# A change to a kernel

A Trainium2 kernel in raw Bass. Each change is traced through the code before it is run; then its result is given, and at the end why.

## The inputs

From the reference program:

~~~python
kernel_name = 'mk_adaln_attn_ffn_d1_seqx_r8_93ae92'
~~~

The reference program's inputs, by name, type and shape:

~~~text
x: float32 [128, 32, 128]
itok_B_0_2: int32 [128]
itok_B_0_63: int32 [128]
L0_cond_W1: float32 [128, 32]
L0_cond_b1: float32 [32]
L0_cond_v: float32 [32]
L0_attn_W_kv_down: float32 [128, 128]
L0_attn_W_k_up: float32 [128, 128]
L0_attn_W_v_up: float32 [128, 128]
L0_attn_W_q: float32 [128, 128]
L0_attn_W_q_rope: float32 [128, 32]
L0_attn_W_k_rope: float32 [128, 32]
L0_attn_W_o: float32 [128, 128]
L0_cond2_W: float32 [64, 128, 128]
L0_cond2_b: float32 [64, 128]
L0_ffn_gate_w: float32 [64, 128]
L0_ffn_gate_bias: float32 [64]
L0_ffn_We_gate: float32 [64, 128, 64]
L0_ffn_We_up: float32 [64, 128, 64]
L0_ffn_We_down: float32 [64, 64, 128]
L0_ffn_Ws_gate: float32 [128, 64]
L0_ffn_Ws_up: float32 [128, 64]
L0_ffn_Ws_down: float32 [64, 128]
~~~

## The kernel

This version passes the check below. Parts that the changes do not touch are left out, as marked.

~~~python
import numpy as np
import concourse.bass as bass
from concourse import mybir
from concourse.alu_op_type import AluOpType as ALU
from contextlib import ExitStack
F32 = mybir.dt.float32
F32R = mybir.dt.float32r
I32 = mybir.dt.int32
ACT = mybir.ActivationFunctionType
AX = mybir.AxisListType.X
P = 128
D = 128
SEQ = 32
NSEQ = 128
HEADS, HD = 16, 8
ROPE = 32
TOK = 512
NBLK = NSEQ * SEQ // TOK
TILES = TOK // P
SPT = P // SEQ
SPB = TOK // SEQ
CATS = 64
E, F = 64, 64
GROUPS, PER_GROUP, TOP_GROUPS, TOP_K = 8, 8, 4, 8
ROUTE_SCALE = 2.5
NPAIR = E // 2
UNITS = NPAIR + 1
ATT_SCALE = 1.0 / float(np.sqrt(HD + ROPE))
MASKED = -1.0e30
HG = 4
NG = HEADS // HG
VC = HD + 1
# ... lines 33 to 66 left out
def adaln_attention_moe(nc, x_tok, x_feat, prompt, cats, cond_w, cond_b, weights, consts, gate_bias,
                        we_gate, we_up, we_down, ws_gu, ws_down, out):
    ctx = ExitStack()
    with ctx:
        def sb(name, shape, dt=F32):
            return ctx.enter_context(nc.sbuf_tensor(name, shape, dt))
        def sem(name):
            return ctx.enter_context(nc.semaphore(name))
        w = sb("w", [P, W_TOTAL])
        c = sb("c", [P, C_TOTAL])
        W = {n: w[:, a:a + k] for n, (a, k) in W_COLS.items()}
        C = {n: c[:, a:a + k] for n, (a, k) in C_COLS.items()}
        with ExitStack() as early:
            def sb_early(name, shape):
# ... lines 81 to 93 stand in the diff
        k_w, v_w = sb("k_w", [P, D]), sb("v_w", [P, D])
        rope_w = sb("rope_w", [P, P])
        vrep = sb("vrep", [P, TILES, SEQ])
        gbias = sb("gbias", [P, E])
        cat_row = sb("cat_row", [CATS, NSEQ], I32)
        cat_bias = sb("cat_bias", [P, NSEQ])
        xf = sb("xf", [P, TOK])
        s_t = sb("s_t", [P, NG, TILES * HG * SEQ])
        small = sb("small", [P, 16])
        h_feat = sb("h_feat", [P, TOK])
        q_sb = sb("q_sb", [P, TOK])
        k_blk = sb("k_blk", [P, HG, TOK])
        wcat = k_blk[:, :, :].rearrange("p a b -> p (a b)").rearrange("p (s h) -> p s h", h=D)
        v_blk = sb("v_blk", [P, TILES, SPT, NG, HG * VC])
        pt_sb = sb("pt_sb", [P, 2, NG * P])
        rot = pt_sb[0:2 * ROPE]
        rope_sum = sb("rope_sum", [2 * ROPE, TOK])
        k_rope = sb("k_rope", [ROPE, TOK])
# ... lines 112 to 116 left out
        x2_next = sb("x2_next", [P, TOK])
        c2_tok = att[:, :, :, :].rearrange("p t h d -> p (t h d)")
        c2 = sb("c2", [P, TOK])
        score = sb("score", [P, TILES, E])
        biased = sb("biased", [P, TILES, E])
        rt = sb("rt", [P, 3, TILES * E])
        best = sb("best", [P, TILES, 8])
        cw = sb("cw", [P, TILES, E])
# ... lines 125 to 133 stand in the diff
        xt_in = [x_early[:, 4, :], x_early[:, 5, :]] + [xf[:, :]] * (NBLK - 2)
        q_first = x_early[:, 0:NG, :]
        wcat_first = wd_raw[:, NPAIR - SPB:NPAIR, :]
# ... lines 137 to 143 stand in the diff
        onehot = c2[0:CATS, D:D + NSEQ]
        cw_dram = nc.dram_tensor("cw_scratch", [E, NSEQ * SEQ], F32).ap()
        banks = ctx.enter_context(nc.psum_tensor("banks", [P, 8, 512], F32))
        A0, A1, A2, G0, G1, U0, U1, Y = [banks[:, i, :] for i in range(8)]
        G, U = [G0, G1], [U0, U1]
        first_scores = [A2, A1, G0, G1]
        first_bank = [Y, A1]
        S = {}
        for name in """cond_in consts_in proj_in prompt_in cats_in x_in0 x_in1 x_in2 xt_in0 xt_in1 xt_in blank pt_blank
                vrep_ready onehot_ready pool_chain pool_spread
                ws_in split_hi split_lo setup fold_ps folded cat_ps cat_read hidden_ps tanh_done score_ps pool_sub pool_exp
                pool_prob pooled_ps pooled_ready
                cwb_ps pick_ready res_in krope_in krope_ready wcat_in cw_stored y_free cwb_in0 cwb_in1 cwb_in2 cwb_in3
                q_ps rope_ps k_ps k_again_ps q_ready rot_ready rope_summed k_ready v_ps v_ready rope_score_ps rope_mask_ready
                score_tile_ps score_read biased_tile sub_tile prob_tile probT_ps probT_ready av_ps att_ready attT_ps attT_ready
                wo_ps x2_ready c2tok_ps c2tok_ready c2_ps c2_ready gate_ps tanh_gate score_ready biased_ready cw_ready cwT_ps cwT_ready
# ... lines 160 to 183 stand in the diff
            return A0 if p == LENT else U[0] if p == NPAIR else G[p % 2]
        def up_bank(p):
            return A2 if p == LENT else U[p % 2]
        def wait(eng, name, value):
            if not (isinstance(value, int) and value <= 0):
                eng.wait_ge(S[name], value)
# ... lines 190 to 196 stand in the diff
        ROUTE_FULL = {22: [0], 23: [2], 24: [4], 25: [6, 7], 26: [9], 27: [11], 28: [13], 29: [15]}
        ROUTE_HALF = {23: 1, 24: 3, 25: 5, 26: 8, 27: 10, 28: 12, 29: 14}
        WARM_BLANK = 8
        WARM = {12: 1, 13: 1, 14: 1, 15: 1}
        def half_tile(i):
            k, m = divmod(i, 3)
# ... lines 203 to 208 stand in the diff
            cond = W_COLS["kvT"][0]
            sp.dma_start(w[:, 0:cond], weights[:, 0:cond]).then_inc(S["cond_in"], 16)
            sp.dma_start(xf_in[0], x_feat[:, bass.ts(0, TOK)]).then_inc(S["x_in0"], 16)
            sp.dma_start(pt_i, prompt).then_inc(S["prompt_in"], 16)
            sp.dma_start(w[:, cond:], weights[:, cond:]).then_inc(S["proj_in"], 16)
            sp.dma_start(xt_in[0].rearrange("p (t d) -> p t d", d=D), x_tok[:, 0:TILES, :]).then_inc(S["xt_in0"], 16)
            for i in range(1, 4):
                sp.dma_start(xf_in[i], x_feat[:, bass.ts(i, TOK)]).then_inc(S["x_in1"], 16)
# ... lines 217 to 226 stand in the diff
            kinds = []
            def attention_loads(p, blk):
                if p == 0:
                    wait(sp, "x2_ready", blk)
                    if blk >= 2:
                        sp.wait_ge(S["pooled_ps"], blk + 1)
                    sp.sem_inc(S["load_turn"], 1)
                    sp.dma_start(xf[:, :], x_feat[:, bass.ds(blk * TOK, TOK)]).then_inc(S["res_in"], 16)
                elif p == 7 and blk >= 2:
                    sp.wait_ge(S["rope_summed"], blk + 1)
                    sp.dma_start(k_rope[:, :], rope_sum[ROPE:2 * ROPE, :]).then_inc(S["krope_in"], 16)
                elif p in range(9, 13):
                    if p == 9:
                        kinds.clear()
                    for s in range(4 * (p - 9), 4 * (p - 9) + 4):
                        kinds.append(sp.value_load(cat_row[0:1, bass.ds(blk * SPB + s, 1)], min_val=0, max_val=CATS - 1))
                elif p in range(13, 17):
                    if p == 13 and not opening(blk):
                        sp.wait_ge(S["score_tile_ps"], blk * TILES + TILES)
                    for s in range(4 * (p - 13), 4 * (p - 13) + 4):
                        sp.dma_start((wcat_first if opening(blk) else wcat)[:, s, :], cond_w[bass.ds(kinds[s] * D, D), :]).then_inc(S["wcat_in"], 16)
                elif p == 21 and 0 < blk < NBLK - 1:
                    sp.wait_ge(S["x2_ready"], blk + 1)
                    sp.sem_inc(S["load_turn"], 1)
# ... lines 251 to 265 stand in the diff
                for step, blk in steps_in(p, following, last):
                    attention_loads(step, blk)
                if p < NPAIR and (prev or p >= 2):
                    if not prev and 2 + NCW <= p < 4 + NCW:
                        sp.wait_ge(S["hid_ready"], p - NCW + 1)
                    else:
                        sp.wait_ge(S["weighted"], b * NPAIR + (NPAIR + p - NCW + 1))
                    if p == (0 if prev else 2):
                        sp.sem_inc(S["load_turn"], 1)
                        sp.wait_ge(S["c2tok_ps"], b + 1)
                        sp.wait_ge(S["cw_stored"], (b + 1) * 32)
# ... lines 277 to 289 stand in the diff
        def _(act):
            def turned_probs(t, blk):
                act.wait_ge(S["probT_ps"], blk * TILES + t + 1)
                if t >= 2:
                    act.wait_ge(S["av_ps"], blk * TILES + t - 1)
                nc.scalar.copy(pt_sb[:, t % 2, :], ((U[0], A1)[t % 2] if opening(blk) else A1)[:, :]).then_inc(S["probT_ready"], 1)
# ... lines 296 to 300 left out
            def pooled_out(i):
# ... lines 302 to 306 left out
                nc.scalar.copy(h_feat[:, :], (A0 if i == 0 else G[1] if i == 1 else A1)[:, :]).then_inc(S["pooled_ready"], 1)
            def attention_step(p, blk):
                if 1 <= p < 5:
                    if p == 1:
# ... lines 311 to 314 left out
                        else:
                            last = nc.scalar.copy(q_sb[:, :], A2[:, :])
# ... lines 317 to 319 left out
                elif 5 <= p < 9:
# ... lines 321 to 323 left out
                    for r in range(HG):
                        src = A0[32 * s:32 * s + 32, :].rearrange("p (t c r d) -> p t c r d", t=TILES, c=NG, r=HG)
                        dst = v_blk[32 * r:32 * r + 32, :, s, :, r * VC:r * VC + HD]
                        last = nc.scalar.copy(dst, src[:, :, :, r, :])
# ... lines 328 to 336 left out
                elif p == EXPS:
                    for t in range(TILES):
# ... lines 339 to 341 left out
                        if t == 2 and not opening(blk):
                            rounded(blk - 1, p - AHEAD)
                elif 12 <= p < 16 and not opening(blk):
                    turned_probs(p - 12, blk)
                elif p == 17:
                    act.wait_ge(S["attT_ps"], blk + 1)
                    nc.scalar.copy((y if opening(blk) else att_feat)[:, :], A1[:, :]).then_inc(S["attT_ready"], 1)
                elif p == 19:
                    act.wait_ge(S["c2tok_ps"], blk + 1)
                    nc.scalar.copy(c2_tok, A1[:, :]).then_inc(S["c2tok_ready"], 1)
# ... lines 352 to 361 left out
                elif p == CWT:
                    act.wait_ge(S["cwT_ps"], blk + 1)
                    wait(act, "cw_stored", blk * 32)
                    nc.scalar.copy(cw_feat[:, :], (Y if opening(blk) else A0)[:, 0:TOK // 2]).then_inc(S["cwT_ready"], 1)
                elif p == CWT + 1:
                    dst = cw_dram[:, bass.ds(blk * TOK, TOK)].rearrange("e (u two n) -> e u two n", two=2, n=P)
                    act.wait_ge(S["cwT_ready"], blk + 1)
                    for i in range(2):
                        act.dma_start(dst[:, :, i, :], cw_feat[E * i:E * i + E, :].rearrange("e (u n) -> e u n", n=P))\
                            .then_inc(S["cw_stored"], 16)
            def round_input(blk, par):
                if not opening(blk):
                    act.wait_ge(S["gate_done"], (blk - 1) * UNITS + 1)
                act.wait_ge(S["c2_ready"], blk + 1)
# ... lines 376 to 382 stand in the diff
                    act.wait_ge(S["ws_in"], 32)
                    nc.scalar.copy(wg_hi[:, NPAIR, :], wg_raw[:, NPAIR, :])
                    nc.scalar.copy(wd_hi[0:F, NPAIR, :], wd_raw[0:F, NPAIR, :]).then_inc(S["split_hi"], 1)
            act.dma_start(c[:, :], consts).then_inc(S["consts_in"], 16)
            act.sem_inc(S["y_free"], 16)
            act.wait_ge(S["blank"], 1)
            nc.scalar.activation(small[:, :], small[:, :], ACT.Tanh).then_inc(S["blank"], 1)
            def pool_hidden(g):
                act.wait_ge(S["hidden_ps"], g + 1)
                n = P * (POOLED[g][1] - POOLED[g][0])
                nc.scalar.activation(pool_act[g][:, 0:n], (A0, G[0], U[1])[g][:, 0:n], ACT.Tanh, bias=W["b1"])\
                    .then_inc(S["tanh_done"], 1)
            def pool_exp(g):
                act.wait_ge(S["pool_sub"], g + 1)
                part = pool_p[:, TILES * POOLED[g][0]:TILES * POOLED[g][1], :]
                nc.scalar.activation(part, part, ACT.Exp).then_inc(S["pool_exp"], 1)
# ... lines 399 to 404 stand in the diff
            nc.scalar.copy(k_w[:, :], A2[:, 0:D])
            nc.scalar.copy(v_w[:, :], A2[:, D:2 * D])
            for i in range(2):
                nc.scalar.copy(rope_w[:, 2 * ROPE * i:2 * ROPE * i + ROPE], W["qr"][:, bass.ts(i, ROPE)])
                last = nc.scalar.copy(rope_w[:, 2 * ROPE * i + ROPE:2 * ROPE * (i + 1)],
                                      A2[:, 2 * D + ROPE * i:2 * D + ROPE * (i + 1)])
# ... lines 411 to 421 stand in the diff
                    split(2)
                    split(3)
                elif p == 17:
                    act.wait_ge(S["cat_ps"], 1)
                    nc.scalar.copy(cat_bias[:, :], Y[:, P:2 * P]).then_inc(S["cat_read"], 1)
                    split(4)
                    split(5)
                elif p == 18:
                    pooled_out(1)
                elif p == 19:
                    split(6)
# ... lines 433 to 435 left out
                elif p == 21:
                    split(7)
            attention_step(1, 1)
            for i in range(8, BEFORE_UNITS):
                split(i)
# ... lines 441 to 467 stand in the diff
                    elif prev:
                        rounded(b - 1, UNITS - 1)
                for step, blk in steps:
                    attention_step(step, blk)
                    if step == ROUND:
# ... lines 473 to 475 left out
                if p == Y_STORED and prev:
                    act.wait_ge(S["y_ready"], b + 1)
                    act.dma_start(out[:, bass.ds(b * TOK - TOK, TOK)], y[:, :]).then_inc(S["y_free"], 16)
                if not prev and p in SPLITS:
                    split(SPLITS[p])
                if p == X2_MOVED:
                    act.wait_ge(S["y_free"], b * 16 + 16)
                    nc.scalar.copy(y[:, :], x2_next[:, :]).then_inc(S["x2_moved"], 1)
            pipeline(unit)
            rounded(NBLK - 1, UNITS - 1)
            act.wait_ge(S["y_ready"], NBLK + 1)
            act.dma_start(out[:, bass.ts(NBLK - 1, TOK)], y[:, :]).then_inc(S["y_free"], 16)
        @block.gpsimd
        def _(pool):
# ... lines 490 to 492 left out
            def attention_step(p, blk):
                if 6 <= p < 10:
                    t = p - 6
                    pool.wait_ge(S["biased_tile"], blk * TILES + t + 1)
                    s = s_t[:, t, :].rearrange("p (h k) -> p h k", k=SEQ)
                    nc.gpsimd.tensor_sub(s, s, head_max[:, t, :].unsqueeze(2).to_broadcast([P, TILES * HG, SEQ]))\
                        .then_inc(S["sub_tile"], 1)
                elif p == 20:
                    pool.wait_ge(S["score_ready"], blk + 1)
                    nc.gpsimd.tensor_add(biased[:, :, :], score[:, :, :],
                                         gbias[:, :].unsqueeze(1).to_broadcast([P, TILES, E])).then_inc(S["biased_ready"], 1)
            def split(i):
                pool.wait_ge(S["split_hi"], i + 1)
                if i < NSPLIT:
                    hi, lo, raw = half_tile(i)
                    nc.gpsimd.tensor_sub(lo, raw, hi.bitcast(F32)).then_inc(S["split_lo"], 1)
                else:
                    nc.gpsimd.tensor_sub(wg_lo[:, NPAIR, :], wg_raw[:, NPAIR, :], wg_hi[:, NPAIR, :].bitcast(F32))
                    nc.gpsimd.tensor_sub(wd_lo[0:F, NPAIR, :], wd_raw[0:F, NPAIR, :],
                                         wd_hi[0:F, NPAIR, :].bitcast(F32)).then_inc(S["split_lo"], 1)
# ... lines 513 to 520 left out
            pool.wait_ge(S["consts_in"], 16)
            for u in range(2):
                for i in range(2):
                    pair = C["ident"][:, E * i + 2 * u:E * i + 2 * u + 2].unsqueeze(1).to_broadcast([P, F, 2])
                    last = nc.gpsimd.tensor_copy(pick[:, u, i, :].rearrange("p (f two) -> p f two", two=2), pair)
# ... lines 526 to 538 stand in the diff
                split(i)
# ... lines 540 to 550 stand in the diff
            pipeline(unit)
        @block.vector
        def _(dve):
            steps = [0]
            def chain(ins, blk):
                steps[0] += 1
                ins.then_inc(S["dve_chain"], 1)
                dve.wait_ge(S["dve_chain"], blk * CHAIN + steps[0])
# ... lines 559 to 568 left out
            def after_chain(blk):
                dve.wait_ge(S["dve_chain"], blk * CHAIN + steps[0])
# ... lines 571 to 573 left out
            def attention_step(p, blk):
                if p == 0:
                    steps[0] = 0
# ... lines 577 to 622 left out
                elif p == 20:
                    dve.wait_ge(S["c2_ps"], blk + 1)
                    nc.vector.tensor_add(c2[:, :].rearrange("p (s t) -> p s t", t=SEQ),
                                         A0[:, :].rearrange("p (s t) -> p s t", t=SEQ),
                                         cat_bias[:, bass.ds(blk * SPB, SPB)].unsqueeze(2).to_broadcast([P, SPB, SEQ]))\
                        .then_inc(S["c2_ready"], 1)
                elif p in ROUTE_FULL:
                    for step in ROUTE_FULL[p]:
                        routing(step, blk)
# ... lines 632 to 650 left out
            def routing(step, blk):
# ... lines 652 to 691 left out
                elif step == 15:
# ... lines 693 to 697 left out
                    assert steps[0] == CHAIN, steps[0]
                    return
                steps[0] += 1
                last.then_inc(S["dve_chain"], 1)
                if step + 1 in (6, 8, 11, 12):
# ... lines 703 to 708 left out
            kind, is_kind, target = stats[:, 0, :], [stats[:, 1 + k, :] for k in range(2)], stats[:, 3, :]
            count = [stats[:, 4 + k, :] for k in range(2)]
            largest, row_sum = stats[:, 6, :], stats[:, 7, :]
# ... lines 712 to 715 left out
            def select(first, last):
                n = TILES * (last - first)
                return nc.vector.tensor_tensor(
                    sel[:, TILES * first:TILES * last, :], C["side"].unsqueeze(1).to_broadcast([P, n, SEQ]),
                    target[:, TILES * first:TILES * last].unsqueeze(2).to_broadcast([P, n, SEQ]), ALU.is_equal)
            def pool_scores(g):
                n = SEQ * TILES * (POOLED[g][1] - POOLED[g][0])
                part = tiles_of(pool_p, g)
                dve.wait_ge(S["score_ps"], g + 1)
                setup(nc.vector.scalar_tensor_tensor(
                    part, tiles_of(sel, g), MASKED, (A1, U[0], U[0])[g][:, 0:n].rearrange("p (n l) -> p n l", l=SEQ),
                    ALU.mult, ALU.add))
                setup(nc.vector.tensor_reduce(tiles_of(largest, g), part, AX, ALU.max))
                nc.vector.tensor_sub(part, part, over_row(largest, g)).then_inc(S["pool_sub"], 1)
# ... lines 730 to 737 left out
            def spread_part(i, s):
# ... lines 739 to 741 left out
                nc.vector.transpose(pool_pt[rows, :, s, :], pool_p[rows, bass.ts(i, TILES), :]).then_inc(S["pool_spread"], 1)
            def spread(i):
                for s in range(SPT):
                    spread_part(i, s)
            nc.vector.memset(small[:, :], 0.0).then_inc(S["blank"], 1)
            dve.sem_inc(S["weighted"], NPAIR)
# ... lines 748 to 760 left out
            pool_scores(0)
# ... lines 762 to 774 left out
            for p in range(UNITS):
                attention_half_step(p, 0)
                attention_step(p, 0)
                if p == 5:
                    pool_scores(1)
# ... lines 780 to 783 left out
                elif p == 18:
                    pool_scores(2)
# ... lines 786 to 792 left out
            attention_step(0, 1)
            attention_step(5, 1)
            def total(blk):
                dve.wait_ge(S["down_done"], blk * UNITS + UNITS)
                dve.wait_ge(S["x2_moved"], blk + 1)
                nc.vector.tensor_add(y[:, :], Y[:, :], y[:, :]).then_inc(S["y_ready"], 1)
# ... lines 799 to 807 stand in the diff
                dve.wait_ge(S["silu_done"], b * UNITS + p + 1)
# ... lines 809 to 815 stand in the diff
                if p < NPAIR:
                    dve.wait_ge(S["up_done"], b * NPAIR + p + 1)
# ... lines 818 to 841 stand in the diff
                    attention_step(step, blk)
                    if step == LOW:
                        rest_of_input(blk, 1 - par)
            gate_up(0)
            gate_up(1)
# ... lines 847 to 849 left out
        def _(pe):
            def mm(dst, lhsT, rhs, **k):
                k.setdefault("start", True)
                k.setdefault("stop", True)
                return nc.tensor.matmul(dst, lhsT, rhs, **k)
# ... lines 855 to 865 left out
            def value_products(blk):
                pe.wait_ge(S["rot_ready"], blk + 1)
                for t in range(TILES):
                    last = mm(A0[:, bass.ts(t, P)], h_feat[:, bass.ts(t, P)], v_w[:, :])
                last.then_inc(S["v_ps"], 1)
            def attention_step(p, blk):
# ... lines 872 to 876 left out
                elif p == 5:
# ... lines 878 to 884 left out
                    for s in range(SPB):
                        t, r = divmod(s, SPT)
                        last = mm(A2[32 * r:32 * r + 32, bass.ts(t, SEQ)], rope_sum[0:ROPE, bass.ts(s, SEQ)],
                                  k_rope[:, bass.ts(s, SEQ)])
                    last.then_inc(S["rope_score_ps"], 1)
                elif p == 6 and opening(blk):
# ... lines 891 to 893 left out
                    for t in range(TILES):
                        for g in range(NG):
                            for r in range(SPT):
                                tok = bass.ts(t * SPT + r, SEQ)
                                last = mm(first_scores[t][32 * r:32 * r + 32, bass.ts(g, P)], q_first[:, g, tok], k_blk[:, :, tok])
                        last.then_inc(S["score_tile_ps"], 1)
                elif p in (6, 8) and not opening(blk):
                    pair = (p - 6, p - 5)
                    if p == 6:
                        pe.wait_ge(S["rope_mask_ready"], blk + 1)
                        pe.wait_ge(S["k_ready"], blk * HG + HG)
                        if blk == 1:
                            pe.wait_ge(S["hid_ready"], 2)
                    else:
                        pe.wait_ge(S["score_read"], blk * NG + 2)
                    for s in range(SPB):
                        t, r = divmod(s, SPT)
                        for g in pair:
                            rows = slice(32 * g, 32 * g + 32)
                            last = mm((A2, A1)[g % 2][32 * r:32 * r + 32, bass.ts(t, P)], q_sb[rows, bass.ts(s, SEQ)],
                                      k_blk[rows, :, bass.ts(s, SEQ)], tile_position=(32 * g, 32 * r))
                    last.then_inc(S["score_tile_ps"], 2)
                if 12 <= p < 16:
# ... lines 917 to 926 left out
                    for g in range(NG):
                        probs = s_t[:, t, bass.ts(g, P)] if opening(blk) else s_t[:, g, bass.ts(t, P)]
                        last = nc.tensor.transpose(((U[0], A1)[t % 2] if opening(blk) else A1)[:, bass.ts(g, P)], probs, C["ident"])
                    last.then_inc(S["probT_ps"], 1)
                if 13 <= p < 17:
                    t = p - 13
                    pe.wait_ge(S["probT_ready"], blk * TILES + t + 1)
                    if t == 0:
                        if opening(blk):
                            pe.wait_ge(S["v_ready"], TILES)
                        else:
                            pe.wait_ge(S["weighted"], blk * NPAIR + LENT + 1)
                    elif t == 1 and opening(blk):
                        pe.wait_ge(S["biased_tile"], 1)
                    elif t == 1:
                        pe.wait_ge(S["hid_ready"], (blk - 1) * UNITS + LENT + 1)
                    elif t >= 2:
                        pe.wait_ge(S["att_ready"], blk * TILES + t - 1)
                    for g in range(NG):
                        for r in range(SPT):
                            last = mm((A0, A2)[t % 2][32 * r:32 * r + 32, bass.ts(g, HG * VC)],
                                      pt_sb[:, t % 2, g * P + 32 * r:g * P + 32 * r + 32], v_blk[:, t, r, g, :])
                    last.then_inc(S["av_ps"], 1)
                elif p == 17:
                    pe.wait_ge(S["att_ready"], blk * TILES + TILES)
                    for t in range(TILES):
                        last = nc.tensor.transpose(A1[:, bass.ts(t, P)], att[:, t, :, :].rearrange("p h d -> p (h d)"),
# ... lines 954 to 958 left out
                elif p == 19:
                    pe.wait_ge(S["x2_ready"], blk + 1)
                    pe.wait_ge(S["wcat_in"], blk * (16 * SPB) + 16 * SPB)
                    for s in range(SPB):
                        t, r = divmod(s, SPT)
                        last = mm(A1[32 * r:32 * r + 32, bass.ts(t, D)], x2_next[:, bass.ts(s, SEQ)],
                                  (wcat_first if opening(blk) else wcat)[:, s, :])
                    last.then_inc(S["c2tok_ps"], 1)
                elif p == 20:
                    pe.wait_ge(S["c2tok_ready"], blk + 1)
                    for t in range(TILES):
                        last = nc.tensor.transpose(A0[:, bass.ts(t, P)], c2_tok[:, bass.ts(t, D)], C["ident"])
                    last.then_inc(S["c2_ps"], 1)
                elif p == 21:
                    pe.wait_ge(S["c2_ready"], blk + 1)
                    for t in range(TILES):
                        last = mm(A2[:, bass.ts(t, E)], c2[:, bass.ts(t, P)], W["gate"])
# ... lines 976 to 978 left out
                elif p == CWT:
                    pe.wait_ge(S["cw_ready"], blk + 1)
                    for t in range(0, TILES, 2):
                        last = nc.tensor.transpose((Y if opening(blk) else A0)[:, bass.ts(t // 2, P)], cw[:, t:t + 2, :].rearrange("p t e -> p (t e)"),
# ... lines 983 to 985 left out
            for _ in range(WARM_BLANK):
                mm(U[1][:, 0:P], pool_pt[:, 0, :, :].rearrange("p s j -> p (s j)"), pool_pt[:, 0, :, :].rearrange("p s j -> p (s j)"))
            def warm(n, dst=U[1]):
                for _ in range(n):
                    mm(dst[:, 0:P], C["ident"], C["ident"])
            def pool_hidden(g):
                first, last = POOLED[g]
                pe.wait_ge(S[f"x_in{g}"], 16 * (last - first))
                for i in range(first, last):
                    for t in range(TILES):
                        ins = mm((A0, G[0], U[1])[g][32 * t:32 * t + 32, bass.ts(i - first, P)], W["w1"],
                                 xf_in[i][:, bass.ts(t, P)])
                ins.then_inc(S["hidden_ps"], 1)
            def pool_scores(g):
                n = POOLED[g][1] - POOLED[g][0]
                pe.wait_ge(S["tanh_done"], g + 1)
                dst = (A1, U[0], U[0])[g][:, 0:P * n].rearrange("p (i t l) -> p i t l", t=TILES, l=SEQ)
                hidden = pool_act[g][:, 0:P * n].rearrange("p (i n) -> p i n", n=P)
                for t in range(TILES):
                    for s in range(SPT):
                        last = mm(dst[32 * s:32 * s + 32, :, t, :], vrep[:, t, :], hidden[:, :, bass.ts(s, SEQ)])
                last.then_inc(S["score_ps"], 1)
            def pool_out(i):
                pe.wait_ge(S["pool_spread"], SPT * (i + 1))
# ... lines 1010 to 1017 left out
                dst = A0 if i == 0 else G[1] if i == 1 else A1
                for t in range(TILES):
                    last = mm(dst[:, bass.ts(t, P)], xt_in[i][:, bass.ts(t, D)], pool_pt[:, t, :, :].rearrange("p s j -> p (s j)"))
                last.then_inc(S["pooled_ps"], 1)
            pe.wait_ge(S["cond_in"], 16)
            pe.wait_ge(S["consts_in"], 16)
            pool_hidden(0)
            warm(2)
            pe.wait_ge(S["vrep_ready"], 1)
            pool_scores(0)
# ... lines 1028 to 1040 stand in the diff
                elif p == 16:
                    pool_scores(2)
                elif p == 9:
                    pe.wait_ge(S["onehot_ready"], 1)
                    mm(Y[:, P:2 * P], cat_table, onehot).then_inc(S["cat_ps"], 1)
# ... lines 1046 to 1054 left out
                if p >= 9:
                    warm(WARM.get(p, 0), Y)
            def first_weights():
                pe.wait_ge(S["cat_read"], 1)
                warm(7, Y)
                attention_step(CWT, 0)
# ... lines 1061 to 1063 left out
                for u in range(2):
                    dst = first_bank[u].rearrange("p (u two n) -> p two u n", two=2, n=P)
                    for i in range(2):
                        last = mm(dst[:, i], pick[:, u, i, :], cw_feat[:, :])
                    last.then_inc(S["cwb_ps"], 1)
            def three(dst, w_hi, w_lo, m_hi, m_lo, first, final):
                mm(dst, w_hi, m_hi, start=first, stop=False)
                mm(dst, w_lo, m_hi, start=False, stop=False)
                return mm(dst, w_hi, m_lo, start=False, stop=final)
            def down(b, p):
                n = P if p < NPAIR else F
                pe.wait_ge(S["lo_ready"], b * UNITS + p + 1)
                if b == 0 and p % 4 == 0:
                    pe.wait_ge(S["split_lo"], 3 * (p // 4) + 3 if p < NPAIR else NSPLIT + 1)
                if p == 0:
# ... lines 1079 to 1085 stand in the diff
                    pe.wait_ge(S["split_lo"], 3 * (p // 4) + 2 if p < NPAIR else NSPLIT + 1)
                if p == LENT:
                    if following is not None:
# ... lines 1089 to 1095 stand in the diff
                three(gate_bank(p)[:, :], wg_hi[:, p, :], wg_lo[:, p, :], c_hi[par][:, :], c_lo[par][:, :], True, True)\
                    .then_inc(S["gate_done"], 1)
            def up(b, p, par, following, prev):
# ... lines 1099 to 1105 stand in the diff
                elif p == 0 and prev:
                    pe.wait_ge(S["hid_ready"], b * UNITS)
                three(up_bank(p)[:, :], wu_hi[:, p, :], wu_lo[:, p, :], c_hi[par][:, :], c_lo[par][:, :], True, True)\
                    .then_inc(S["up_done"], 1)
            def unit(b, p, par, following, last, prev):
                if p == 0:
                    pe.wait_ge(S["c_lo_ready"], b + 1)
                    if not prev:
                        pe.wait_ge(S["rot_ready"], 2)
                        pe.wait_ge(S["pool_sub"], 3)
                ahead = not prev and p in (2, 3)
                if not ahead:
                    gate(b, p, par, following)
                if p >= NH:
                    down(b, p - NH)
                elif prev:
# ... lines 1122 to 1128 stand in the diff
                elif not prev and p == 1:
                    attention_step(5, 1)
                    for q in (2, 3):
                        gate(b, q, par, following)
                    first_weights()
                    for q in (2, 3):
                        up(b, q, par, following, prev)
                for step, blk in steps:
                    attention_step(step, blk)
            pe.sem_inc(S["y_ready"], 1)
            pipeline(unit)
            for p in range(UNITS - NH, UNITS):
                down(NBLK - 1, p)
def kernel(x, itok_B_0_2, itok_B_0_63, L0_cond_W1, L0_cond_b1, L0_cond_v, L0_attn_W_kv_down, L0_attn_W_k_up,
# ... lines 1143 to 1150 left out
    def experts_in(a):
        a = np.asarray(a).reshape(NPAIR, 2, D, F)
        return np.ascontiguousarray(np.transpose(a, (2, 0, 3, 1)).reshape(D, E * F))
    def experts_out(a):
        a = np.asarray(a).reshape(NPAIR, 2, F, D)
        return np.ascontiguousarray(np.transpose(a, (2, 1, 0, 3)).reshape(2 * F, NPAIR * D))
    tokens = np.asarray(x).reshape(NSEQ * SEQ, D)
    arrays = {
        "x_tok": tokens.reshape(NBLK * TILES, P, D).transpose(1, 0, 2),
        "x_feat": tokens.T,
        "prompt": np.repeat(np.asarray(itok_B_0_2).reshape(NSEQ // SPT, SPT).T, SEQ, axis=0),
        "cats": np.asarray(itok_B_0_63).reshape(1, NSEQ),
# ... lines 1163 to 1170 left out
        "we_gate": experts_in(L0_ffn_We_gate),
        "we_up": experts_in(L0_ffn_We_up),
        "we_down": experts_out(L0_ffn_We_down),
        "ws_gu": np.concatenate([np.asarray(L0_ffn_Ws_gate), np.asarray(L0_ffn_Ws_up)], 1),
        "ws_down": np.asarray(L0_ffn_Ws_down),
# ... lines 1176 to 1182 left out
    result = nc.dram_tensor("out_feat", (D, NSEQ * SEQ), F32, kind="ExternalOutput").ap()
    adaln_attention_moe(nc, *args, result)
    got = run_bass_kernel_spmd(nc, [feeds], core_ids=[0]).results[0]["out_feat"]
    return np.ascontiguousarray(got.T.reshape(NSEQ, SEQ, D))
~~~

## The check

Each version is built for the chip and then run in the instruction-level simulator with its race detector on. The run must end, and the outputs must be finite and agree with the reference within bounds. A version can fail by a data race, a semaphore race, a deadlock, NaN or inf, wrong values, a read of memory that it has not written, or a refusal by the build. The simulator fills memory that was never written with NaN and refuses most reads of bytes that still belong to an earlier tile. The race detector takes semaphore waits and drains, with what follows from them, as order. Queue order serves between TensorE's matmuls and transposes, except in the row-tile case below; on another engine it does not order a compute instruction's write after an earlier compute instruction's read, whatever the distance. It also counts as data races, when nothing orders them, two engines on one PSUM bank and 32-partition quadrant, reads included; two matmuls from different row tiles of one tiling mode into one bank and quadrant; and two Pool instructions in which different Q7 cores both read or both write the same 16 partitions, the cores being counted from each operand's start partition. A wait on an engine's compute instruction covers its earlier compute instructions. Most reads of SBUF or PSUM bytes last written under another tensor's name are refused, padding included.

## Change 1, to the kernel above

~~~diff
--- before.py
+++ after.py
@@ -81,13 +81,14 @@
                 return early.enter_context(nc.sbuf_tensor(name, shape, F32))
             wg_raw, wu_raw = sb_early("wg_raw", [P, UNITS, P]), sb_early("wu_raw", [P, NPAIR, P])
             wd_raw = sb_early("wd_raw", [P, UNITS, D])
+            stats = sb_early("stats", [P, 8, NSEQ // SPT])
+            pick = sb_early("pick", [P, 2, 2, P])
             x_early = sb_early("x_early", [P, 6, TOK])
-            pick = sb_early("pick", [P, 2, 2, P])
-            stats = sb_early("stats", [P, 8, NSEQ // SPT])
         wg_lo, wu_lo = sb("wg_lo", [P, UNITS, P], F32R), sb("wu_lo", [P, NPAIR, P], F32R)
         wd_lo = sb("wd_lo", [P, UNITS, D], F32R)
-        hid_hi, hid_lo = sb("hid_hi", [P, 3, TOK], F32R), sb("hid_lo", [P, 3, TOK], F32R)
+        NH = 4
         c_hi1, c_lo1 = sb("c_hi1", [P, TOK], F32R), sb("c_lo1", [P, TOK], F32R)
+        hid_hi, hid_lo = sb("hid_hi", [P, NH, TOK], F32R), sb("hid_lo", [P, NH, TOK], F32R)
         wg_hi, wu_hi = sb("wg_hi", [P, UNITS, P], F32R), sb("wu_hi", [P, NPAIR, P], F32R)
         wd_hi = sb("wd_hi", [P, UNITS, D], F32R)
         c_hi0, c_lo0 = sb("c_hi0", [P, TOK], F32R), sb("c_lo0", [P, TOK], F32R)
@@ -125,9 +126,7 @@
         cw_feat = sb("cw_feat", [2 * E, TOK // 2])
         c_hi, c_lo = [c_hi0, c_hi1], [c_lo0, c_lo1]
         NCW = 4
-        NH = 3
         cwb = sb("cwb", [P, NCW, TOK])
-        act_w = sb("act_w", [P, NH, TOK])
         hid = sb("hid", [P, NH, TOK])
         y = sb("y", [P, TOK])
         xf_in = [x_early[:, i, :] for i in range(4)] + [cwb[:, i, :] for i in range(4)]
@@ -137,7 +136,7 @@
         pool_pt = sb("pool_pt", [P, TILES, SPT, SEQ])
         pool_p = sb("pool_p", [P, NBLK * TILES, SEQ])
         tiles32 = "p a (n l) -> p (a n) l"
-        sel = act_w[:, 0:2, :].rearrange(tiles32, l=SEQ)
+        sel = hid[:, 0:2, :].rearrange(tiles32, l=SEQ)
         pool_act = [s_t[:, 0, :], s_t[:, 1, :], rt[:, :, :].rearrange("p a n -> p (a n)")]
         pt_i = best[:, :, :].rearrange("p a n -> p (a n)")[:, 0:NSEQ // SPT].bitcast(I32)
         cat_table = c2[0:CATS, 0:D]
@@ -160,24 +159,32 @@
                 dve_chain c_hi_ready c_lo_ready x2_moved gate_done silu_done up_done weighted hid_ready hi_ready
                 lo_ready down_done y_ready load_turn""".split():
             S[name] = sem(name)
-        w_in = [sem(f"w_in{i}") for i in range(3 * (NPAIR // 4))]
+        w_in = [sem(f"w_in{i}") for i in range(3 * (NPAIR // 8))]
         cwb_in = [S[f"cwb_in{i}"] for i in range(4)]
         AHEAD = 5
         STEPS = 33
         EXPS = 10
         LENT = EXPS - AHEAD + 1
         OVER = 4
-        Y_STORED = 3
+        Y_STORED = 4
         X2_MOVED = 9
         def steps_in(p, b, last=False):
             if last or b is None:
                 return [(p + AHEAD, b)] if b is not None and p + AHEAD < STEPS else []
             return [(p + AHEAD, b)] if p + AHEAD < STEPS else [(p + AHEAD - STEPS, b + 1)]
+        def steps_behind(p, b, prev, moved, last=False):
+            if not prev and p in moved:
+                return [(step, 1) for step in moved[p]]
+            return steps_in(p, b, last)
+        TWO_TILES = {0: [], 1: [6, 7], 2: [], 3: [8, 9], 4: []}
+        SECOND_ROUND = {3: [], 4: [8]}
         def pipeline(unit):
             for b in range(NBLK):
                 following = b + 1 if b + 1 < NBLK else None
                 for p in range(UNITS):
                     unit(b, p, b % 2, following, b == NBLK - 2, b > 0)
+        def slot(b, p):
+            return (b * UNITS + p) % NH
         def opening(blk):
             return isinstance(blk, int) and blk == 0
         def gate_bank(p):
@@ -190,7 +197,7 @@
         POOLED = [(0, 1), (1, 4), (4, 8)]
         NSPLIT = 24
         BEFORE_UNITS = 8
-        SPLITS = {1: 8, 4: 9, **{p: p + 4 for p in range(6, 17)}, 25: 21, 26: 22, 27: 23, 28: 24}
+        SPLITS = {**{p: p + 2 for p in range(6, 18)}, 25: 20, 26: 21, 27: 22, 28: 23, 29: 24}
         CHAIN = 21
         CWT = 31
         ROUND, LOW = 22, 30
@@ -203,6 +210,9 @@
             part = slice(4 * k, 4 * k + 4)
             return tuple(a[:, part, :].rearrange("p a b -> p (a b)")
                          for a in ((wg_hi, wg_lo, wg_raw), (wu_hi, wu_lo, wu_raw), (wd_hi, wd_lo, wd_raw))[m])
+        def weight_pair(k, m):
+            raw = (wg_raw, wu_raw, wd_raw)[m][:, 8 * k:8 * k + 8, :].rearrange("p a b -> p (a b)")
+            return raw, (we_gate, we_up, we_down)[m][:, bass.ts(k, 2 * TOK)]
         block = ctx.enter_context(nc.Block())
         @block.sync
         def _(sp):
@@ -217,10 +227,8 @@
             sp.dma_start(cat_row[:, :], cats.to_broadcast([CATS, NSEQ])).then_inc(S["cats_in"], 16)
             sp.dma_start(cat_table, cond_b).then_inc(S["cats_in"], 16)
             sp.dma_start(gbias[:, :], gate_bias.to_broadcast([P, E])).then_inc(S["cats_in"], 16)
-            def weight_load(i):
-                k, m = divmod(i, 3)
-                src = (we_gate, we_up, we_down)[m][:, bass.ts(k, TOK)]
-                sp.dma_start(half_tile(i)[2], src).then_inc(w_in[i], 16)
+            def weight_load(k, m):
+                sp.dma_start(*weight_pair(k, m)).then_inc(w_in[3 * k + m], 16)
             def token_load(i, name):
                 sp.dma_start(xt_in[i].rearrange("p (t d) -> p t d", d=D), x_tok[:, bass.ts(i, TILES), :])\
                     .then_inc(S[name], 16)
@@ -251,15 +259,21 @@
                     token_load(blk + 1, "xt_in")
             for i in range(4, NBLK):
                 sp.dma_start(xf_in[i], x_feat[:, bass.ts(i, TOK)]).then_inc(S["x_in2"], 16)
-            for i in range(6):
-                weight_load(i)
             token_load(1, "xt_in1")
             sp.wait_ge(S["cats_in"], 48)
             for p in range(9, 17):
                 attention_loads(p, 0)
             attention_loads(0, 0)
-            for i in range(6, 14):
-                weight_load(i)
+            for m in range(3):
+                weight_load(1, m)
+            for k in (2, 3):
+                for m in range(2):
+                    weight_load(k, m)
+            sp.dma_start(wg_raw[:, NPAIR, :], ws_gu).then_inc(S["ws_in"], 16)
+            sp.dma_start(wd_raw[0:F, NPAIR, :], ws_down).then_inc(S["ws_in"], 16)
+            sp.wait_ge(S["c2tok_ps"], 1)
+            for k in (2, 3):
+                weight_load(k, 2)
             for p in range(AHEAD):
                 attention_loads(p, 1)
             def unit_loads(b, p, par, following, last, prev):
@@ -277,13 +291,6 @@
                     sp.sem_inc(S["load_turn"], 1)
                     src = cw_dram[2 * p:2 * p + 2, bass.ds(b * TOK, TOK)].unsqueeze(0).to_broadcast([F, 2, TOK])
                     sp.dma_start(cwb[:, p % NCW, :], src).then_inc(cwb_in[p % NCW], 16)
-                if not prev and 2 <= p < 12:
-                    if p == 2:
-                        sp.wait_ge(S["c2tok_ps"], 1)
-                    weight_load(p + 12)
-                elif not prev and p == 12:
-                    sp.dma_start(wg_raw[:, NPAIR, :], ws_gu).then_inc(S["ws_in"], 16)
-                    sp.dma_start(wd_raw[0:F, NPAIR, :], ws_down).then_inc(S["ws_in"], 16)
             pipeline(unit_loads)
             sp.wait_ge(S["y_free"], 16 * NBLK + 16)
         @block.scalar
@@ -376,7 +383,7 @@
                 nc.scalar.copy(c_hi[par][:, :], c2[:, :]).then_inc(S["c_hi_ready"], 1)
             def split(i):
                 if i < NSPLIT:
-                    act.wait_ge(w_in[i], 16)
+                    act.wait_ge(w_in[3 * (i // 6) + i % 3], 16)
                     hi, lo, raw = half_tile(i)
                     nc.scalar.copy(hi, raw).then_inc(S["split_hi"], 1)
                 else:
@@ -399,6 +406,8 @@
             act.wait_ge(S["cond_in"], 16)
             act.wait_ge(S["consts_in"], 16)
             pool_hidden(0)
+            for m in range(3):
+                act.dma_start(*weight_pair(0, m)).then_inc(w_in[m], 16)
             pool_exp(0)
             act.wait_ge(S["proj_in"], 16)
             act.wait_ge(S["fold_ps"], 1)
@@ -411,11 +420,12 @@
             last.then_inc(S["folded"], 1)
             pool_hidden(1)
             pooled_out(0)
-            split(0)
-            split(1)
             for p in range(CWT):
                 attention_step(p, 0)
-                if p == 8:
+                if p == 4:
+                    split(0)
+                    split(1)
+                elif p == 8:
                     pool_exp(1)
                 elif p == EXPS:
                     pool_hidden(2)
@@ -441,27 +451,30 @@
             def silu(b, p):
                 act.wait_ge(S["gate_done"], b * UNITS + p + 1)
                 if p < NPAIR:
-                    if b == 0 and p == NH:
-                        act.wait_ge(S["hid_ready"], 1)
-                    dst = act_w[:, p % NH, :] if b == 0 and p < 4 else gate_bank(p)[:, :]
+                    dst = hid[:, p, :] if b == 0 and p < 4 else gate_bank(p)[:, :]
                     nc.scalar.activation(dst, gate_bank(p)[:, :], ACT.Silu).then_inc(S["silu_done"], 1)
                 else:
-                    act.wait_ge(S["hid_ready"], b * UNITS + p - NH + 1)
-                    nc.scalar.activation(act_w[0:F, p % NH, :], gate_bank(p)[0:F, :], ACT.Silu)\
+                    act.wait_ge(S["lo_ready"], b * UNITS + p - NH + 1)
+                    nc.scalar.activation(hid[0:F, slot(b, p), :], gate_bank(p)[0:F, :], ACT.Silu)\
                         .then_inc(S["silu_done"], 1)
             def rounded(b, p):
                 act.wait_ge(S["hid_ready"], b * UNITS + p + 1)
-                if b == 0 and p == NH:
-                    act.wait_ge(S["down_done"], 1)
                 n = P if p < NPAIR else F
-                nc.scalar.copy(hid_hi[0:n, p % NH, :], hid[0:n, p % NH, :]).then_inc(S["hi_ready"], 1)
+                nc.scalar.copy(hid_hi[0:n, slot(b, p), :], hid[0:n, slot(b, p), :]).then_inc(S["hi_ready"], 1)
             def unit(b, p, par, following, last, prev):
                 steps = steps_in(p, following, last)
+                first = not prev and p < 4
                 lent = following is not None and p in (LENT, LENT + 1)
-                silu(b, p)
+                if not first or p < 2:
+                    silu(b, p)
                 if p == 1 and not prev:
+                    silu(b, 2)
+                    silu(b, 3)
                     attention_step(CWT, 0)
                     attention_step(CWT + 1, 0)
+                if first and p == 3:
+                    attention_step(p + AHEAD, 1)
+                    steps = []
                 if not lent:
                     if p > 0:
                         rounded(b, p - 1)
@@ -526,13 +539,11 @@
             last.then_inc(S["pick_ready"], 1)
             rope_add(0)
             pool.wait_ge(S["krope_ready"], 1)
-            for i in range(2):
-                split(i)
             for p in range(UNITS):
                 if p == 20:
                     pool.wait_ge(S["cats_in"], 48)
                 attention_step(p, 0)
-                if 12 <= p < 17:
+                if 10 <= p < 17:
                     split(p - 10)
             pool.wait_ge(S["cw_ready"], 1)
             for i in range(7, BEFORE_UNITS):
@@ -540,11 +551,11 @@
             def unit(b, p, par, following, last, prev):
                 pool.wait_ge(S["hi_ready"], b * UNITS + p + 1)
                 n = P if p < NPAIR else F
-                nc.gpsimd.tensor_sub(hid_lo[0:n, p % NH, :], hid[0:n, p % NH, :],
-                                     hid_hi[0:n, p % NH, :].bitcast(F32)).then_inc(S["lo_ready"], 1)
+                nc.gpsimd.tensor_sub(hid_lo[0:n, slot(b, p), :], hid[0:n, slot(b, p), :],
+                                     hid_hi[0:n, slot(b, p), :].bitcast(F32)).then_inc(S["lo_ready"], 1)
                 if not prev and p in SPLITS:
                     split(SPLITS[p])
-                for step, blk in steps_in(p, following, last):
+                for step, blk in steps_behind(p, following, prev, TWO_TILES, last):
                     if step == 1:
                         rope_add(blk)
                     attention_step(step, blk)
@@ -799,9 +810,9 @@
             def gate_up(p):
                 dve.wait_ge(S["silu_done"], p + 1)
                 dve.wait_ge(S["up_done"], p + 1)
-                nc.vector.tensor_mul(act_w[:, p % NH, :], act_w[:, p % NH, :], U[p % 2]).then_inc(S["weighted"], 1)
+                nc.vector.tensor_mul(hid[:, p, :], hid[:, p, :], U[p % 2]).then_inc(S["weighted"], 1)
             def unit(b, p, par, following, last, prev):
-                now = steps_in(p, following, last)
+                now = steps_behind(p, following, prev, TWO_TILES, last)
                 if p == NH - 1 and prev:
                     total(b - 1)
                 first = b == 0 and p < 4
@@ -809,7 +820,9 @@
                 if p < NPAIR and not first:
                     loaded = b * NPAIR // NCW + p // NCW + 1 - (1 if p % NCW < 2 else 0)
                     dve.wait_ge(cwb_in[p % NCW], 16 * loaded)
-                    nc.vector.tensor_mul(act_w[:, p % NH, :], gate_bank(p)[:, :], cwb[:, p % NCW, :])\
+                    if b * UNITS + p >= NH:
+                        dve.wait_ge(S["lo_ready"], b * UNITS + p - NH + 1)
+                    nc.vector.tensor_mul(hid[:, slot(b, p), :], gate_bank(p)[:, :], cwb[:, p % NCW, :])\
                         .then_inc(S["weighted"], 1)
                 for step, blk in now:
                     attention_half_step(step, blk)
@@ -818,24 +831,19 @@
                     dve.wait_ge(S["weighted"], (b + 1) * NPAIR + p + 1)
                 else:
                     dve.wait_ge(S["down_done"], b * UNITS + p - NH + 1)
-                if b == 0 and p == NH:
-                    dve.wait_ge(S["lo_ready"], 1)
                 n, up = (P, up_bank(p)[:, :]) if p < NPAIR else (F, gate_bank(p)[F:2 * F, :])
                 if first and p < 2:
                     dve.wait_ge(S["cwb_ps"], p + 1)
                     up = first_bank[p]
                 elif first:
-                    if p == 2:
-                        gate_up(3)
                     dve.wait_ge(cwb_in[p % NCW], 16)
                     up = cwb[:, p % NCW, :]
-                nc.vector.tensor_mul(hid[0:n, p % NH, :], act_w[0:n, p % NH, :], up).then_inc(S["hid_ready"], 1)
+                nc.vector.tensor_mul(hid[0:n, slot(b, p), :], hid[0:n, slot(b, p), :], up).then_inc(S["hid_ready"], 1)
                 if not prev and p == 1:
                     gate_up(2)
+                    gate_up(3)
                 elif not prev and p == 5:
                     pool_weights(2)
-                if not prev and p == 0:
-                    now = []
                 for step, blk in now:
                     if step == 0:
                         rotate(blk)
@@ -1028,13 +1036,15 @@
             pe.wait_ge(S["proj_in"], 16)
             first, width = W_COLS["k"][0], 2 * D + 2 * ROPE
             mm(A2[:, 0:width], W["kvT"], w[:, first:first + width]).then_inc(S["fold_ps"], 1)
+            warm(5)
             pool_hidden(1)
             warm(2)
             pool_out(0)
-            pool_scores(1)
             pe.wait_ge(S["setup"], 2)
             first_products(0)
             for p in range(CWT):
+                if p == 1:
+                    pool_scores(1)
                 attention_step(p, 0)
                 if p == 6:
                     pool_hidden(2)
@@ -1079,7 +1089,7 @@
                     if b == 0:
                         pe.wait_ge(S["weighted"], NPAIR + 1)
                     pe.wait_ge(S["y_ready"], b + 1)
-                three(Y[:, :], wd_hi[0:n, p, :], wd_lo[0:n, p, :], hid_hi[0:n, p % NH, :], hid_lo[0:n, p % NH, :],
+                three(Y[:, :], wd_hi[0:n, p, :], wd_lo[0:n, p, :], hid_hi[0:n, slot(b, p), :], hid_lo[0:n, slot(b, p), :],
                       p == 0, p == UNITS - 1).then_inc(S["down_done"], 1)
             def gate(b, p, par, following):
                 if b == 0 and p % 4 == 0:
@@ -1089,7 +1099,7 @@
                         pe.wait_ge(S["v_ready"], following * TILES + TILES)
                 elif p == NPAIR:
                     pe.wait_ge(S["hid_ready"], b * UNITS + (p - 1))
-                elif b == 0 and p in (2, 3, 4):
+                elif b == 0 and p in (2, 3, 4, 5):
                     pe.wait_ge(S["silu_done"], p - 1)
                 else:
                     pe.wait_ge(S["weighted"], (b + 1) * NPAIR + (p - 3 if p == LENT + 2 else p - 1))
@@ -1099,7 +1109,7 @@
                 if p == LENT:
                     if following is not None:
                         pe.wait_ge(S["score_read"], following * TILES + TILES - 1)
-                elif b == 0 and p in (2, 3, 4):
+                elif b == 0 and p in (2, 3, 4, 5):
                     pe.wait_ge(S["weighted"], NPAIR + p - 1)
                 elif p >= 2:
                     pe.wait_ge(S["hid_ready"], b * UNITS + (p - 3 if p == LENT + 2 else p - 1))
@@ -1122,7 +1132,7 @@
                     down(b - 1, UNITS + p - NH)
                 if p < NPAIR and not ahead:
                     up(b, p, par, following, prev)
-                steps = steps_in(p, following, last)
+                steps = steps_behind(p, following, prev, SECOND_ROUND, last)
                 if not prev and p == 0:
                     value_products(1)
                     steps = []
~~~

### Trace

1. Inventory.
   - Early tensors: `stats` and `pick` move ahead of `x_early`. `c_hi1`/`c_lo1` move ahead of `hid_hi`/`hid_lo`, which get 4 slots. `act_w` goes, `hid` gets 4 slots, and `sel` aliases `hid[:,0:2]`.
   - `w_in` has 12 semaphores for paired 8-tile loads. `Y_STORED` becomes 4. New `steps_behind`, `TWO_TILES`, `SECOND_ROUND`, `slot` and a new `SPLITS`.
   - SP: loads regrouped, with the `c2tok_ps` wait moved ahead of the units.
   - ACT: loads of pair 0, splits 0 and 1 at p 4, silu 2 and 3 in unit 1, step 8 early in unit 3.
   - Pool: splits 0 and 1 at p 10 and 11, slots, step lists.
   - DVE: in-place `hid`, a `lo_ready` wait, `gate_up(3)` in unit 1.
   - PE: `warm(5)`, `pool_scores(1)` at p 1, gate/up waits extended to p 5, step 8 in unit 4.

2. Space: `act_w` frees 6144 bytes; `hid`, `hid_hi` and `hid_lo` each gain 2048. The net is 0.

3. Early overlay. After the three raw tensors, `stats` is 0–1024, `pick` 1024–3072, `x_early` 3072–15360. Over them lie `c_hi1` 0–2048, `c_lo1` 2048–4096, `hid_hi` 4096–12288, `hid_lo` 12288–20480. The raw/lo pairs still coincide exactly. Does `pool_weights(2)` at DVE unit 5 still need `stats` once `hid_hi` is live? `stats` meets only `c_hi1`, which ACT writes at step 22, unit 17, after `c2_ready` 2, a later DVE instruction. `pick` is last read in `first_weights`, before `c2_ps` 2. `hid_hi` is first written after `hid_ready` 1, which follows `cwb_ps` 1 and so all PE reads of `x_early`. Each overlap has a semaphore path.

4. `sel` in `hid`: ACT's first write there is silu(0,0), behind `gate_done` 1. PE unit 0 waits `pool_sub` 3, after the last selection product. That covers the alias.

5. Weight loads. `half_tile(i)` has k=i//3 and its pair is i//6, so semaphore `3*(i//6)+i%3` is right: i=23 gives 11, i=8 gives 5. Source `ts(k, 1024)` matches 8 tiles of 128. `wcat_first` is `wd_raw` tiles 16–31; wd pairs 2 and 3 load after `c2tok_ps` 1, so the DMA cannot overwrite rows still being read. Can SP hang at that wait? PE step 19 needs `wcat_in` 256 and `x2_ready` 1; wcat and block 0 residual loads are issued earlier. Pair 0 comes from ACT's queue, and each `w_in` semaphore has one DMA.

6. Split schedule: units 6–17 do 8–19; 25–29 do 20–24; 0–7 come earlier. Gate 28 needs `split_lo` 22, from Pool unit 26 after rounded(26) in ACT unit 27, which needs only gate 27 and hid 26. Up 28 needs 23, from Pool unit 27, which needs silu(28), and gate 28 is issued before up 28. Down 24, in PE unit 28, needs 21; gate 32 needs 25, from Pool unit 29. Pool's prologue splits reach 6 at p 16, waiting for ACT p 19, with no return dependency visible. No cycle.

7. Slots. `slot(b,p)=(33b+p)%4`, so a slot's former user is four products back. DVE writes p=4 after `lo_ready` 1; p=0 of block 1 waits 30, product (0,29). Pool's low part waits for ACT's high part, so both readers of `hid` are covered. silu(32) waits `33b+29`. For `hid_hi`, rounded(p) waits `hid_ready`, which follows `up_done`; PE issues down(p-4) before up(p). For p=32 DVE waits `down_done` 33b+29. Both in-place multiplications are separated by `weighted`.

8. First four products. Old step 8 order aside, do the banks hold? Gate 5 writes G[1] after `silu_done` 4, i.e. silu(3) read G[1]. Up 5 writes U[1] after `weighted` 36, i.e. `gate_up(3)`. Gate 4 and up 4 use 3 and 35. Gate 8 needs `weighted` 37, product 4 on G[0]. All reads are finished.

9. Cycle in unit 1? ACT waits for `gate_done` 4 before step CWT. PE issues gates 2 and 3 before `first_weights`, and those need only `silu_done` 1 and 2. CWT then yields `cwT_ready`, PE forms `cwb_ps`, up 2 and up 3 need `weighted` 33 and 34 (already made), and DVE finishes hid 1, `gate_up(2)` and `gate_up(3)`. PE step 6 then sees `hid_ready` 2. This runs through.

10. Step 8 in PE unit 4 while DVE and Pool take steps 8, 9 in unit 3: PE needs gate 4 (`silu_done` 3), down 0 (`lo_ready` 1), up 4 (`weighted` 35), and `score_read` 6, from steps 6 and 7 in DVE unit 1. None needs DVE's unit 3 tail. Printed PE code has no step 9 work beyond the omitted lines. Up 6 on A2 still waits `score_read` 7.

11. `attention_half_step` runs ahead of the hid product, and now half step 7 runs in unit 1 before `hid_ready` 2, while half step 5 of block 1 no longer runs. If half step 7 awaited scores, PE step 6 would wait on `hid_ready` 2 and stall. Its body is left out. The old order ran half step 6 before `hid_ready` 2 without hanging, so that one does not await PE step 6; nothing printed shows that 5 or 7 does work. This stays open.

12. Output accumulator: total(b-1) moves to unit 3, where down(b-1,32) is now issued; ACT stores at unit 4 after `y_ready` b+1; down(b,0) at unit 4 waits the same count. The tail runs products 29–32. These agree.

13. PE prologue: `warm(5)` uses U[1], and on PE order serves. `pool_scores(1)` at p 1 writes U[0], which DVE reads after `score_ps` 2 at its p 5. Its input `s_t[:,1]` is overwritten only in step 7, after PE's step 6 scores. The omitted product lines hide their banks.

14. Weighing: no printed line gives a fault. The riskiest new access is the in-place write of a `hid` slot, closed by `dve.wait_ge(S["lo_ready"], b * UNITS + p - NH + 1)`. The remaining doubt is the unseen half step, whose failure would be a hang. The forecast is a pass.

Verdict before the run: it passes the check (chance of passing: 72 in 100).

### Result

The version deadlocked.

~~~text
DeadlockException: Deadlock detected!
simulate(): machine quiescent with 29 timeline(s) still parked — deadlock:
  core 0 I-3300: parked on SemWait { wait: SyncWait { sync_type: semaphore, id: 185, ant_name: Some("gate_done"), wait_mode: sem_ge_imm, wait_value: Some(29), wait_reg: None }, receive_overhead_ns: 8 }
  core 0 I-4766: parked on SemWait { wait: SyncWait { sync_type: semaphore, id: 190, ant_name: Some("hi_ready"), wait_mode: sem_ge_imm, wait_value: Some(28), wait_reg: None }, receive_overhead_ns: 35 }
[cut]
~~~

## Trying a fix

The printed part of the cut message shows two waits. `gate_done` 29 is ACT's `silu(0, 28)`; `hi_ready` 28 is Pool at the head of unit 27. Gate 28 waits for `split_lo` 3*(28//4)+2 = 23, hence for split 22. The changed `SPLITS` puts split 22 at 27, behind Pool's wait for `hi_ready` 28. That comes from `rounded(0, 27)`, which ACT issues in unit 28 after `silu(0, 28)`, which needs gate 28: a cycle. Step 6 counted 22 instead of 23. The old table had split 22 at 26. A repair must finish split 22 by Pool unit 26, keeping the order. Moving the last five splits one unit earlier does so and keeps the 6 to 17 run; lowering the gate's count would read unsplit weights. Gates 4 to 24 and the down products meet their counts.

~~~diff
--- before.py
+++ after.py
@@ -198,5 +198,5 @@
         NSPLIT = 24
         BEFORE_UNITS = 8
-        SPLITS = {**{p: p + 2 for p in range(6, 18)}, 25: 20, 26: 21, 27: 22, 28: 23, 29: 24}
+        SPLITS = {**{p: p + 2 for p in range(6, 18)}, 24: 20, 25: 21, 26: 22, 27: 23, 28: 24}
         CHAIN = 21
         CWT = 31
~~~

Pool unit 26 needs `hi_ready` 27, from ACT unit 27 after gate 27, so `split_lo` reaches 23 without gate 28. Gate 32 needs 25, now made in Pool unit 28. Down 24 needs 21, made in unit 24, and down 28 needs 24, made in unit 27. All seventeen splits stay, in order, and no space changes. The remaining risk is a race or wrong slot that the early stop hid at product 32 or in later blocks. Chance of passing: 85 in 100.

The patched version passed the check.

The run confirms that the count at gate 28 can be met and that no later stall, race or wrong value stood behind it; the patched version was not run on a chip. The patch cures the cycle and adds no wait. It gives up only the last five splits' places, each now one unit earlier; the rest of the change stays. The run does not tell which of the five moves were needed. "A repair must finish split 22 by Pool unit 26" was too strict: by the printed lines, a count of 22 at gate 28 with a separate wait for 23 at up 28 would also break the cycle, since ACT's `silu(0, 28)` needs only the gate; that form was not run. No other printed place needs mending.

## Why change 1 failed

The deciding rule comes from the code: a wait in `gate` must be met by an increment that does not itself depend on that gate's result. Before the change the entry `26: 22` kept this, with `split(22)` one Pool unit ahead of the one that waits on ACT's work after gate 28. The same waits could not be met on a chip either: the Trainium skill's page on debugging hangs names an unsatisfiable set of semaphore waits as a cause of hangs.

The trace in hindsight. Step 6 went wrong in "Gate 28 needs `split_lo` 22, from Pool unit 26" and so in "No cycle". The printed wait with `+ 2` stands inside `gate`, between `def gate` and its `three`, so the larger count already holds back the gate. The step gave the count of 23 to `up` alone: up 28 does read the weights of split 22, but its printed lines show no `split_lo` wait.

The step had already written the fatal edge, that Pool unit 27 "needs silu(28)"; with 23 at the gate it closes on itself. Evaluating the printed expression at p = 28 would have shown this before the run.

Step 6's counts of 21 for down 24 and 25 for gate 32 hold. Step 14 found no fault in the printed lines because it rested on step 6's "No cycle" for this schedule; it ranked the `hid` slot as the riskiest access. The stall that step 11 left open is not the one reported: the patched version leaves the early half steps as they were and passes.

To carry over. When a table that places one engine's work in loop units shifts by a unit, evaluate each consumer's wait expression at the function where it stands, find the unit that produces that count, and follow the waits at the head of that unit back to the consumer.
